# Cross-attention with layer norms, residuals and a block-quantised feed-forward layer

A Trainium2 kernel in raw Bass, and a series of changes to it. Each change is traced through the code, then its result is given.

For each batch the vector and gpsimd engines normalise six chunks of tokens, the tensor engine transposes and projects them, and sync DMAs stack high and low fp16 parts into `KA` and `QA`. Eight attention units follow, each with sixteen key steps: `scores` fills `STB`, the scalar engine exponentiates into `PR`, and `weigh` accumulates in `OB` and `LB`, while row maxima for coming units pass through the `MXB` banks to the vector engine. Each unit ends with a reciprocal of `LB` and a write into `AO`, and the batch closes with the output projection, a second norm, block quantisation and the feed-forward product. The engines are ordered only by counting semaphores, several of which start above zero because a setup memset increments them. Loop bodies compute the awaited counts from the batch, unit and step indices.

## The inputs

The reference program's inputs, by name, type and shape:

~~~text
x: float32 [8, 1024, 512]
ctx_1024: float32 [8, 2048, 512]
mask_BxS2_bf1: bool [8, 2048]
L0_xattn_Wq: float32 [512, 512]
L0_xattn_Wk: float32 [512, 512]
L0_xattn_Wv: float32 [512, 512]
L0_xattn_Wo: float32 [512, 512]
L0_xattn_bo: float32 [512]
L0_xattn_g1: float32 [512]
L0_xattn_b1: float32 [512]
L0_xattn_g2: float32 [512]
L0_xattn_b2: float32 [512]
L0_ffn_weight: float32 [512, 512]
L0_ffn_bias: float32 [512]
~~~

## The kernel

This version passes the check below.

~~~python
from contextlib import ExitStack, contextmanager
import concourse.bass as bass
from concourse import mybir
F32, F16, F8, U8 = mybir.dt.float32, mybir.dt.float16, mybir.dt.float8e4, mybir.dt.uint8
ALU, ACT, AX = mybir.AluOpType, mybir.ActivationFunctionType, mybir.AxisListType
P = 128
HALF = 512
EPS = 1e-5
MASK_K = MASK_Q = 60000.0
MAX_SCALE = 256.0
BLOCK = 32
FP6_MAX, SCALE_MIN = 7.5, 1e-30
FP8_STEP = 64.0
def apart(eng, mark):
    eng.sem_inc(mark, 1)
class Chain:
    def __init__(self, eng, sem, mark):
        self.eng, self.sem, self.mark, self.base, self.n = eng, sem, mark, 0, 0
    def did(self, ins):
        ins.then_inc(self.sem, 1)
        self.n += 1
    def settle(self):
        self.eng.wait_ge(self.sem, self.base + self.n)
    def settle_apart(self):
        self.settle()
        apart(self.eng, self.mark)
    @contextmanager
    def loop(self, count, per):
        with self.eng.Fori(0, count) as i:
            base, n = self.base, self.n
            self.base, self.n = base + n + i * per, 0
            yield i
            assert self.n == per, (self.n, per)
            self.base, self.n = base, n + count * per
def build(nc, x, ctx_in, mask, wqT, wkT, wvT, woT, bo, affine_in, w, wb, out):
    B, T, D = x.shape
    C = ctx_in.shape[1]
    H, HD = 16, D // 16
    CC = D // P
    G = H * HD // P
    J = P // HD
    assert (T, C, D, CC, G, J) == (1024, 2048, 512, 4, 4, 4)
    KT = C // P
    NU = 2 * G
    QT = HALF // P
    CCH, XCH = C // HALF, T // HALF
    NCH = CCH + XCH
    NB = D // BLOCK
    SCALE = float(HD) ** -0.5
    TT = T // P
    mask_dram = nc.dram_tensor("mask_rows", [B, C], F16, kind="Internal").ap()
    with ExitStack() as es:
        sb = lambda name, shape, dt: es.enter_context(nc.sbuf_tensor(name, shape, dt))
        sem = lambda name: es.enter_context(nc.semaphore(name))
        KA = sb("keys_stacked", [P, H * C], F16)
        QA = sb("queries_stacked", [P, NU * J * HALF], F16)
        V = sb("values", [P, KT * D], F32)
        WQ, WK, WV, WO, WD = (sb(f"w{n}T", [P, CC, D], F32) for n in "qkvod")
        R = sb("region", [P, 8192], F32)
        T4 = [R[:, 2048 * i:2048 * i + 2048].rearrange("p (c t) -> p c t", c=CC) for i in range(2)]
        X4 = R[:, 4096:6144].rearrange("p (n d) -> p n d", n=4)
        KS = R[:, 6144:8192].bitcast(F16).rearrange("p (s g t) -> p s g t", s=2, g=G)
        PR = [R[:, 2048 * i:2048 * i + 2048].rearrange("p (j t) -> p j t", j=J) for i in range(2)]
        AO = R[:, 4096:8192]
        AOg = AO.rearrange("p (g t) -> p g t", g=G)
        X1 = R[:, 0:4096].rearrange("p (i d) -> p i d", i=TT)
        XD = [V[:, D * i:D * i + D] for i in range(2)]
        XDT = [V[:, D * (2 + i):D * (3 + i)].rearrange("p (c t) -> p c t", c=CC) for i in range(2)]
        RL = sb("row_sums_inverse", [P, HALF], F32)
        Y8 = RL[:, 0:P].bitcast(F8)
        VR = [sb(f"v_tile{i}", [P, P], F32) for i in range(2)]
        bo_all, wb_all = V[:, 4 * D:5 * D], V[:, 5 * D:6 * D]
        ident = sb("ident", [P, P], F32)
        ones = sb("ones", [P, HD], F32)
        zeros = sb("zeros", [HD, P], F16)
        affine = sb("affine", [P, 4, CC], F32)
        stats = sb("stats", [P, 4, 6], F32)
        mv = sb("mean_var", [P, 4, 2], F32)
        ve = sb("var_eps", [P, 4], F32)
        rs = sb("rstd", [P, 4], F32)
        mhalf = sb("minus_half", [P, 4], F32)
        mpart = sb("max_parts", [P, 2, J * QT, 2], F32)
        nmax = sb("minus_max", [P, 2, J * QT], F32)
        mT = [sb(f"max_rows{i}", [J * QT, P], F16) for i in range(2)]
        amax, qscale, inv64, scale64 = (sb(n, [P, NB], F32) for n in ("amax", "qscale", "inv64", "scale64"))
        PS = es.enter_context(nc.psum_tensor("banks", [P, 8, HALF], F32))
        MXB = [PS[:, 0:2, :], PS[:, 2:4, :]]
        STB = [PS[:, 4, :], PS[:, 5, :]]
        OB, LB = PS[:, 6, :], PS[:, 7, :]
        block_of = lambda c: PS[:, c, :]
        s_w = sem("weights_loaded")
        s_id = sem("ident_steps")
        s_cst = sem("constants_set")
        s_msk = sem("mask_steps")
        s_mdr = sem("mask_rows_stored")
        s_mk = sem("mask_row_loaded")
        s_x = sem("tokens_loaded")
        s_ve = sem("variance_ready")
        s_rs = sem("rstd_ready")
        s_nx = sem("tokens_normalised")
        s_tp = sem("transposed")
        s_te = sem("transposed_copied")
        s_pj = sem("projected")
        s_k1 = sem("high_part_written")
        s_k2 = sem("low_part_written")
        s_vv = sem("values_written")
        s_kd = sem("stacked_rows_stored")
        s_mxf = sem("max_scores_made")
        s_mxd = sem("max_scores_reduced")
        s_nm = sem("maxima_ready")
        s_mt = sem("maxima_transposed")
        s_mc = sem("maxima_copied")
        s_mr = sem("maxima_row_stored")
        s_st = sem("scores_made")
        s_ex = sem("exponentials_made")
        s_pv = sem("pv_steps_done")
        s_vr = sem("v_tile_copied")
        s_on = sem("unit_normalised")
        s_xl = sem("residual_loaded")
        s_xb = sem("residual_biased")
        s_op = sem("out_projected")
        s_x1 = sem("x1_made")
        s_nz = sem("x1_normalised")
        s_fb = sem("x1_biased")
        s_xd = sem("quantised")
        s_tt = sem("quantised_transposed")
        s_tc = sem("quantised_copied")
        s_ff = sem("ffn_done")
        s_y = sem("y_made")
        s_out = sem("out_stored")
        s_dve = sem("vector_chain")
        s_aparts = [sem(f"mark{i}") for i in range(3)]
        blk = es.enter_context(nc.Block())
        @blk.sync
        def _(e):
            e.dma_start(R[0:B, 0:C // 4].bitcast(U8), mask).then_inc(s_w, 16)
            for n, (dst, src) in enumerate(((WK, wkT), (WV, wvT), (WQ, wqT), (WO, woT))):
                e.dma_start(dst[:, :, :], src.rearrange("(c p) n -> p c n", p=P)).then_inc(s_w, 16)
            e.dma_start(affine[:, :, :], affine_in).then_inc(s_w, 16)
            e.dma_start(X4, w.rearrange("(n p) c -> p n c", p=P)).then_inc(s_w, 16)
            e.wait_ge(s_msk, 2)
            e.dma_start(mask_dram, R[0:B, 1024:1024 + C // 2].bitcast(F16)).then_inc(s_mdr, 16)
            e.wait_ge(s_mdr, 16)
            e.wait_ge(s_cst, 2)
            e.wait_ge(s_tt, 4)
            with e.Fori(0, B) as b:
                xb = x[bass.ds(b, 1)].rearrange("a (c n p) d -> p (a c) n d", p=P, n=4)
                cb = ctx_in[bass.ds(b, 1)].rearrange("a (c n p) d -> p (a c) n d", p=P, n=4)
                def load(src, first=False):
                    e.dma_start(X4, src).then_inc(s_x, 16)
                def stack(c):
                    e.wait_ge(s_k2, (b * NCH + c + 1) * G)
                    parts = (0, 0, 1) if c < CCH else (0, 1, 0)
                    for i, part in enumerate(parts):
                        for j in range(J):
                            rows = slice(HD * i, HD * i + HD)
                            dst = KAv[rows, :, j, c * HALF:c * HALF + HALF] if c < CCH else QAv[rows, :, c - CCH, j, :]
                            e.dma_start(dst, KS[HD * j:HD * j + HD, part, :, :]).then_inc(s_kd, 16)
                KAv = KA[:, :].rearrange("p (g j t) -> p g j t", g=G, j=J)
                QAv = QA[:, :].rearrange("p (g q j t) -> p g q j t", g=G, q=2, j=J)
                e.dma_start(KA[3 * HD:3 * HD + 1, :].rearrange("p (h t) -> p h t", h=H),
                            mask_dram[bass.ds(b, 1), :].rearrange("b (o t) -> b o t", o=1)
                            .broadcast_to([1, H, C])).then_inc(s_mk, 16)
                load(cb[:, 0])
                for c in range(NCH):
                    if c + 1 < NCH:
                        e.wait_ge(s_tp, b * (CC * NCH) + CC * (c + 1))
                        load(cb[:, c + 1] if c + 1 < CCH else xb[:, c + 1 - CCH])
                    stack(c)
                with e.Fori(0, NU // 2) as g:
                    for q in range(2):
                        e.wait_ge(s_mc, b * NU + 2 * g + q + 1)
                        e.dma_start(QA[3 * HD + 1:3 * HD + 2, bass.ds((2 * g + q) * J * HALF, J * HALF)]
                                    .rearrange("o (r p) -> o r p", p=P), mT[q][:, :]).then_inc(s_mr, 16)
                e.wait_ge(s_pv, b * (NU * KT) + NU * KT + 2)
                for row, src in ((bo_all, bo), (wb_all, wb)):
                    e.dma_start(row, src.rearrange("(a n) -> a n", a=1).broadcast_to([P, D])).then_inc(s_xl, 16)
                for h in range(2):
                    e.dma_start(X1[:, 4 * h:4 * h + 4, :], xb[:, h]).then_inc(s_xl, 16)
                ob = out[bass.ds(b, 1)].rearrange("a (i p) d -> p (a i) d", p=P)
                for i in range(TT):
                    e.wait_ge(s_y, b * TT + i + 1)
                    e.dma_start(ob[:, i, :], X1[:, i, :]).then_inc(s_out, 16)
                e.wait_ge(s_out, b * (16 * TT) + 16 * TT)
                apart(e, s_aparts[1])
        @blk.gpsimd
        def _(e):
            e.memset(ident[:, :], 0.0).then_inc(s_id, 1)
            e.wait_ge(s_id, 1)
            e.affine_select(out=ident[:, :], in_=ident[:, :], compare_op=ALU.not_equal, fill=1.0, base=0,
                            pattern=[[-1, P]], channel_multiplier=1).then_inc(s_id, 1)
            e.memset(ones[:, :], 1.0).then_inc(s_pv, 2)
            e.memset(zeros[:, :], 0.0).then_inc(s_ex, 2)
            e.memset(mhalf[:, :], -0.5).then_inc(s_mxd, 2)
            e.wait_ge(s_mxd, 2)
            e.memset(KA[3 * HD:3 * HD + 2, :], MAX_SCALE).then_inc(s_cst, 1)
            e.wait_ge(s_cst, 1)
            e.memset(QA[3 * HD:3 * HD + 2, :], MASK_Q).then_inc(s_cst, 1)
            e.wait_ge(s_w, 16 * 7)
            e.tensor_copy(R[0:B, 2048:2048 + C], R[0:B, 0:C // 4].bitcast(U8)).then_inc(s_msk, 1)
            e.wait_ge(s_msk, 1)
            e.tensor_scalar(R[0:B, 1024:1024 + C // 2].bitcast(F16), R[0:B, 2048:2048 + C], MASK_K, -MASK_K,
                            ALU.mult, ALU.add).then_inc(s_msk, 1)
            def rstd(count, n=4):
                e.wait_ge(s_ve, count)
                e.tensor_tensor(rs[:, 0:n], ve[:, 0:n], mhalf[:, 0:n], ALU.pow).then_inc(s_rs, 1)
            per = CCH + 2 * XCH + TT
            with e.Fori(0, B) as b:
                with e.Fori(0, CCH + 2 * XCH) as c:
                    rstd(b * per + c + 1)
                e.wait_ge(s_vv, b * KT + KT)
                apart(e, s_aparts[0])
                with e.Fori(0, G) as g:
                    for q in range(2):
                        with e.Fori(0, KT // 2) as k:
                            for u in range(2):
                                s = b * (NU * KT) + (2 * g + q) * KT + 2 * k + u
                                e.wait_ge(s_pv, s + 1)
                                e.tensor_copy(VR[u][:, :], V[:, bass.ds((2 * k + u) * D + g * P, P)]).then_inc(s_vr, 1)
                e.wait_ge(s_xl, b * 64 + 64)
                for i in range(TT + 1):
                    if i < TT:
                        e.tensor_tensor(X1[:, i, :], X1[:, i, :], bo_all, ALU.add).then_inc(s_xb, 1)
                        rstd(b * per + CCH + 2 * XCH + i + 1, 1)
                    if i > 0:
                        e.wait_ge(s_nz, b * TT + i)
                        e.tensor_tensor(X1[:, i - 1, :], X1[:, i - 1, :], wb_all, ALU.add).then_inc(s_fb, 1)
        @blk.vector
        def _(e):
            ch = Chain(e, s_dve, s_aparts[2])
            def norm_stats(tiles, n, count):
                for i, t in enumerate(tiles):
                    ch.did(e.bn_stats(stats[:, i, :], t))
                ch.settle_apart()
                for i in range(n):
                    ch.did(e.bn_aggr(mv[:, i, :], stats[:, i, :]))
                ch.settle()
                e.tensor_scalar(ve[:, 0:n], mv[:, 0:n, 1], EPS, None, ALU.add).then_inc(s_ve, 1)
                e.wait_ge(s_rs, count)
            def centre(dst, src, i):
                return e.tensor_scalar(dst, src, mv[:, i, 0:1], rs[:, i:i + 1], ALU.subtract, ALU.mult)
            def fp6(t):
                tb = t.rearrange("p (k e) -> p k e", e=BLOCK)
                yb = Y8.rearrange("p (k e) -> p k e", e=BLOCK)
                ch.did(e.tensor_reduce(amax[:, :], tb, AX.X, ALU.max, apply_absolute_value=True))
                ch.settle()
                ch.did(e.tensor_scalar(qscale[:, :], amax[:, :], 1.0 / FP6_MAX, SCALE_MIN, ALU.mult, ALU.max))
                ch.settle()
                ch.did(e.reciprocal(inv64[:, :], qscale[:, :]))
                ch.did(e.tensor_scalar(scale64[:, :], qscale[:, :], FP8_STEP, None, ALU.mult))
                ch.settle()
                ch.did(e.tensor_scalar(inv64[:, :], inv64[:, :], 1.0 / FP8_STEP, None, ALU.mult))
                ch.settle_apart()
                ch.did(e.tensor_tensor(yb, tb, inv64[:, :].rearrange("p (k o) -> p k o", o=1)
                                       .broadcast_to([P, NB, BLOCK]), ALU.mult, saturate=False))
                ch.settle_apart()
                return e.tensor_tensor(tb, yb, scale64[:, :].rearrange("p (k o) -> p k o", o=1)
                                       .broadcast_to([P, NB, BLOCK]), ALU.mult)
            e.wait_ge(s_w, 16 * 7)
            for n in range(4):
                fp6(X4[:, n, :]).then_inc(s_xd, 1)
            per_norm, per_unit, per_tile = 8, 2, 8
            per_batch = CCH * per_norm + XCH * (2 * per_norm + 4) + NU * per_unit + TT * per_tile
            calls = CCH + 2 * XCH + TT
            with ch.loop(B, per_batch) as b:
                def norm(c, twice):
                    tiles = [X4[:, i, :] for i in range(4)]
                    e.wait_ge(s_x, b * (16 * NCH) + 16 * c + 16)
                    k = c if not twice else CCH + 2 * (c - CCH)
                    norm_stats(tiles, 4, b * calls + k + 1)
                    if twice:
                        for i in range(4):
                            ch.did(centre(tiles[i], tiles[i], i))
                        ch.settle()
                        norm_stats(tiles, 4, b * calls + k + 2)
                    for i in range(4):
                        last = centre(tiles[i], tiles[i], i)
                    last.then_inc(s_nx, 1)
                def low_parts(c):
                    for i in range(G):
                        e.wait_ge(s_k1, b * (NCH * G) + G * c + i + 1)
                        e.tensor_tensor(KS[:, 1, i, :], block_of(2 + i), KS[:, 0, i, :],
                                        ALU.subtract).then_inc(s_k2, 1)
                norm(0, False)
                for c in range(NCH):
                    if c + 1 < NCH:
                        norm(c + 1, c + 1 >= CCH)
                    low_parts(c)
                NH = 2 * J * QT * NU
                def max_rows(idx, buf, rows):
                    for r in rows:
                        for h in range(2):
                            e.wait_ge(s_mxf, b * NH + idx + 1)
                            e.tensor_reduce(mpart[:, buf, bass.ds(r, 1), h],
                                            MXB[h], AX.XY, ALU.max).then_inc(s_mxd, 1)
                            idx = idx + 1
                def maxima(buf, n):
                    e.wait_ge(s_mxd, b * NH + first_idx(n) + 2)
                    ch.did(e.tensor_reduce(nmax[:, buf, :], mpart[:, buf, :, :], AX.X, ALU.max, negate=True))
                    ch.settle()
                    e.tensor_scalar(nmax[:, buf, :], nmax[:, buf, :], 1.0 / MAX_SCALE, None, ALU.mult).then_inc(s_nm, 1)
                    e.wait_ge(s_mt, b * NU + n + 1)
                    e.wait_ge(s_mr, 16 * (b * NU + n))
                    e.tensor_copy(mT[buf][:, :], PS[0:J * QT, 3, 0:P]).then_inc(s_mc, 1)
                def first_idx(n):
                    if isinstance(n, int) and n == 0:
                        return 32
                    return 40 + 32 * (n - 1) + 24
                def unit(g, q, last):
                    n = 2 * g + q
                    idx = 40 + 32 * n
                    if not (last and q == 1):
                        with e.Fori(0, J - 1) as k:
                            max_rows(idx + 8 * k, 1 - q, [k * QT + t for t in range(QT)])
                        maxima(1 - q, n + 1)
                        if not last:
                            max_rows(idx + 24, q, [(J - 1) * QT + t for t in range(QT)])
                    e.wait_ge(s_pv, b * (NU * KT) + n * KT + KT + 2)
                    ch.did(e.reciprocal(RL[:, :], LB))
                    ch.settle()
                    e.tensor_tensor(AO[:, bass.ds(n * HALF, HALF)], OB, RL[:, :], ALU.mult).then_inc(s_on, 1)
                max_rows(0, 0, range(J * QT))
                maxima(0, 0)
                max_rows(32, 1, [(J - 1) * QT + t for t in range(QT)])
                with ch.loop(G - 1, 4) as g:
                    unit(g, 0, False)
                    unit(g, 1, False)
                unit(G - 1, 0, True)
                unit(G - 1, 1, True)
                def x1_tile(i):
                    e.wait_ge(s_op, b * TT + i + 1)
                    e.wait_ge(s_xb, b * TT + i + 1)
                    e.tensor_tensor(X1[:, i, :], block_of(i % 2), X1[:, i, :], ALU.add).then_inc(s_x1, 1)
                    e.wait_ge(s_x1, b * TT + i + 1)
                    norm_stats([X1[:, i, :]], 1, b * calls + CCH + 2 * XCH + i + 1)
                    if i >= 2:
                        e.wait_ge(s_tt, 4 + b * TT + i - 1)
                    centre(XD[i % 2], X1[:, i, :], 0).then_inc(s_nz, 1)
                    e.wait_ge(s_nz, b * TT + i + 1)
                    fp6(XD[i % 2]).then_inc(s_xd, 1)
                def y_tile(i):
                    e.wait_ge(s_ff, b * TT + i + 1)
                    e.wait_ge(s_fb, b * TT + i + 1)
                    e.tensor_tensor(X1[:, i, :], block_of(4 + i % 2), X1[:, i, :], ALU.add).then_inc(s_y, 1)
                x1_tile(0)
                for i in range(1, TT):
                    x1_tile(i)
                    y_tile(i - 1)
                y_tile(TT - 1)
        @blk.scalar
        def _(e):
            for n in range(4):
                e.wait_ge(s_tt, n + 1)
                e.activation(WD[:, :, n * P:n * P + P], PS[:, n % 2, :].rearrange("p (c t) -> p c t", c=CC),
                             ACT.Copy).then_inc(s_tc, 1)
            with e.Fori(0, B) as b:
                def turned(c, buf, x_side):
                    for cc in range(CC):
                        e.wait_ge(s_tp, b * (CC * NCH) + CC * c + cc + 1)
                        e.activation(T4[buf][:, cc, :], block_of(cc % 2), ACT.Identity,
                                     bias=affine[:, 2 * x_side + 1, cc:cc + 1],
                                     scale=affine[:, 2 * x_side, cc:cc + 1]).then_inc(s_te, 1)
                def high_parts(c, base):
                    e.wait_ge(s_kd, (b * NCH + c) * (16 * 3 * J))
                    for i in range(G):
                        e.wait_ge(s_pj, b * (8 * CCH + 4 * XCH) + base + i + 1)
                        e.activation(KS[:, 0, i, :], block_of(2 + i), ACT.Copy).then_inc(s_k1, 1)
                def values(c, base):
                    for i in range(4):
                        e.wait_ge(s_pj, b * (8 * CCH + 4 * XCH) + base + 4 + i + 1)
                        e.activation(V[:, bass.ds((4 * c + i) * D, D)], block_of(2 + i), ACT.Copy).then_inc(s_vv, 1)
                turned(0, 0, 0)
                for c in range(NCH):
                    base = 8 * min(c, CCH) + 4 * max(c - CCH, 0)
                    high_parts(c, base)
                    if c + 1 < NCH:
                        turned(c + 1, (c + 1) % 2, int(c + 1 >= CCH))
                    if c < CCH:
                        values(c, base)
                with e.Fori(0, NU * KT // 4) as k:
                    for u in range(4):
                        s = b * (NU * KT) + 4 * k + u
                        e.wait_ge(s_pv, s + 1)
                        for j in range(J):
                            e.wait_ge(s_st, J * s + j + 1)
                            e.activation(PR[u % 2][:, j, :], STB[j % 2], ACT.Exp, scale=SCALE).then_inc(s_ex, 1)
                for i in range(TT):
                    e.wait_ge(s_tt, 4 + b * TT + i + 1)
                    if i >= 2:
                        e.wait_ge(s_ff, b * TT + i - 1)
                    e.activation(XDT[i % 2], block_of(2 + i % 2).rearrange("p (c t) -> p c t", c=CC),
                                 ACT.Copy).then_inc(s_tc, 1)
        @blk.tensor
        def _(e):
            def turn(dst, src):
                for i in range(4):
                    mm = e.transpose(dst[:, i * P:i * P + P], src(i), ident[:, :])
                return mm
            e.wait_ge(s_id, 2)
            for n in range(4):
                e.wait_ge(s_xd, n + 1)
                if n >= 2:
                    e.wait_ge(s_tc, n - 1)
                turn(block_of(n % 2), lambda c: X4[:, n, c * P:c * P + P]).then_inc(s_tt, 1)
            e.wait_ge(s_tc, 4)
            e.wait_ge(s_cst, 2)
            e.wait_ge(s_w, 16 * 7)
            with e.Fori(0, B) as b:
                def turn_chunk(c):
                    e.wait_ge(s_nx, b * NCH + c + 1)
                    for cc in range(CC):
                        k = CC * c + cc
                        if k >= 2:
                            e.wait_ge(s_te, b * (CC * NCH) + k - 1)
                        turn(block_of(cc % 2), lambda i: X4[:, i, cc * P:cc * P + P]).then_inc(s_tp, 1)
                def contract(bank, lhs, rhs):
                    for cc in range(CC):
                        mm = e.matmul(bank, lhs(cc), rhs(cc), start=(cc == 0), stop=(cc == CC - 1))
                    return mm
                turn_chunk(0)
                for c in range(NCH):
                    tok = T4[c % 2]
                    W = WK if c < CCH else WQ
                    e.wait_ge(s_te, b * (CC * NCH) + CC * (c + 1))
                    for i in range(G):
                        if 0 < c <= CCH:
                            e.wait_ge(s_vv, b * KT + 4 * (c - 1) + i + 1)
                        elif c > CCH:
                            e.wait_ge(s_k2, (b * NCH + c - 1) * G + i + 1)
                        contract(block_of(2 + i), lambda cc: W[:, cc, i * P:i * P + P],
                                 lambda cc: tok[:, cc, :]).then_inc(s_pj, 1)
                    if c + 1 < NCH:
                        turn_chunk(c + 1)
                    if c < CCH:
                        for i in range(4):
                            e.wait_ge(s_k2, (b * NCH + c) * G + i + 1)
                            contract(block_of(2 + i), lambda cc: tok[:, cc, i * P:i * P + P],
                                     lambda cc: WV[:, cc, :]).then_inc(s_pj, 1)
                NH = 2 * J * QT * NU
                MXR, STR = 3 * HD + 1, 3 * HD + 2
                def max_row(idx, g, q, j, t):
                    n = 2 * g + q
                    for h in range(2):
                        e.wait_ge(s_mxd, b * NH + idx + h + 1)
                        for k in range(2):
                            mm = e.matmul(MXB[h][:, k, :], QA[0:MXR, bass.ds((n * J + j) * HALF + t * P, P)],
                                          KA[0:MXR, bass.ds((g * J + j) * C + (2 * h + k) * HALF, HALF)],
                                          start=True, stop=True)
                        mm.then_inc(s_mxf, 1)
                def turn_maxima(n, buf):
                    e.wait_ge(s_nm, b * NU + n + 1)
                    e.matmul(PS[0:J * QT, 3, 0:P], nmax[:, buf, :], ident[:, :], start=True, stop=True).then_inc(s_mt, 1)
                def scores(g, q, kt):
                    n = 2 * g + q
                    s = b * (NU * KT) + n * KT + kt
                    for j in range(J):
                        e.wait_ge(s_ex, J * s + j + 1)
                        e.matmul(STB[j % 2], KA[0:STR, bass.ds((g * J + j) * C + kt * P, P)],
                                 QA[0:STR, bass.ds((n * J + j) * HALF, HALF)], start=True, stop=True).then_inc(s_st, 1)
                def weigh(g, q, kt, buf, end):
                    s = b * (NU * KT) + (2 * g + q) * KT + kt
                    e.wait_ge(s_ex, J * s + J + 2)
                    e.wait_ge(s_vr, s + 1)
                    for j in range(J):
                        e.matmul(OB[HD * j:HD * j + HD, :], VR[buf][:, HD * j:HD * j + HD], PR[buf][:, j, :],
                                 start=False, stop=end, skip_group_check=True)
                    for j in range(J):
                        mm = e.matmul(LB[HD * j:HD * j + HD, :], ones[:, :], PR[buf][:, j, :],
                                      start=False, stop=end, skip_group_check=True)
                    mm.then_inc(s_pv, 1)
                def unit(g, q, last):
                    n = 2 * g + q
                    idx = 40 + 32 * n
                    more = not (last and q == 1)
                    e.wait_ge(s_mr, 16 * (b * NU + n) + 16)
                    scores(g, q, 0)
                    e.wait_ge(s_on, b * NU + n)
                    for bank in (OB, LB):
                        e.matmul(bank[:, 0:2], zeros[:, :], zeros[:, 0:2], start=True, stop=False,
                                 skip_group_check=True)
                    ng, nq = (g, 1) if q == 0 else (g + 1, 0)
                    with e.Fori(0, J - 1) as k:
                        for u in range(4):
                            scores(g, q, 4 * k + u + 1)
                            if more:
                                max_row(idx + 8 * k + 2 * u, ng, nq, k, u)
                            weigh(g, q, 4 * k + u, u % 2, False)
                    scores(g, q, KT - 3)
                    weigh(g, q, KT - 4, 0, False)
                    if more:
                        turn_maxima(n + 1, 1 - q)
                    for u in (1, 2, 3):
                        if u < 3:
                            scores(g, q, KT - 3 + u)
                        if not last:
                            for t in ((0,), (1,), (2, 3))[u - 1]:
                                if t == 0:
                                    e.wait_ge(s_mc, b * NU + n + 2)
                                max_row(idx + 24 + 2 * t, g + 1, q, J - 1, t)
                        weigh(g, q, KT - 4 + u, u % 2, u == 3)
                e.wait_ge(s_kd, (b * NCH + NCH) * (16 * 3 * J))
                e.wait_ge(s_mk, b * 16 + 16)
                e.wait_ge(s_vv, b * KT + KT)
                for j in range(J):
                    for t in range(QT):
                        max_row(8 * j + 2 * t, 0, 0, j, t)
                turn_maxima(0, 0)
                e.wait_ge(s_mc, b * NU + 1)
                for t in range(QT):
                    max_row(32 + 2 * t, 0, 1, J - 1, t)
                with e.Fori(0, G - 1) as g:
                    unit(g, 0, False)
                    unit(g, 1, False)
                unit(G - 1, 0, True)
                unit(G - 1, 1, True)
                e.wait_ge(s_on, b * NU + NU)
                for i in range(TT + 1):
                    if i < TT:
                        if i >= 2:
                            e.wait_ge(s_x1, b * TT + i - 1)
                        contract(block_of(i % 2), lambda cc: AOg[:, cc, i * P:i * P + P],
                                 lambda cc: WO[:, cc, :]).then_inc(s_op, 1)
                    if i > 0:
                        k = i - 1
                        e.wait_ge(s_xd, 4 + b * TT + k + 1)
                        if k >= 2:
                            e.wait_ge(s_tc, 4 + b * TT + k - 1)
                        turn(block_of(2 + k % 2), lambda c: XD[k % 2][:, c * P:c * P + P]).then_inc(s_tt, 1)
                        e.wait_ge(s_tc, 4 + b * TT + k + 1)
                        if k >= 2:
                            e.wait_ge(s_y, b * TT + k - 1)
                        contract(block_of(4 + k % 2), lambda cc: XDT[k % 2][:, cc, :],
                                 lambda cc: WD[:, cc, :]).then_inc(s_ff, 1)
def kernel(x, ctx_1024, mask_BxS2_bf1, L0_xattn_Wq, L0_xattn_Wk, L0_xattn_Wv, L0_xattn_Wo, L0_xattn_bo,
           L0_xattn_g1, L0_xattn_b1, L0_xattn_g2, L0_xattn_b2, L0_ffn_weight, L0_ffn_bias):
    import numpy as np
    import concourse.bacc as bacc
    from concourse.bass_utils import run_bass_kernel_spmd
    lay = np.ascontiguousarray
    ins = {
        "x": lay(x), "context": lay(ctx_1024), "mask": lay(mask_BxS2_bf1).view(np.uint8),
        "wqT": lay(np.transpose(L0_xattn_Wq)), "wkT": lay(np.transpose(L0_xattn_Wk)),
        "wvT": lay(np.transpose(L0_xattn_Wv)), "woT": lay(np.transpose(L0_xattn_Wo)), "bo": lay(L0_xattn_bo),
        "affine": lay(np.stack([np.asarray(a).reshape(-1, P).T for a in
                                (L0_xattn_g2, L0_xattn_b2, L0_xattn_g1, L0_xattn_b1)], axis=1)),
        "w": lay(L0_ffn_weight), "wb": lay(L0_ffn_bias),
    }
    nc = bacc.Bacc("TRN2", target_bir_lowering=False, num_devices=1)
    aps = [nc.dram_tensor(f"in_{k}", a.shape, mybir.dt.from_np(a.dtype), kind="ExternalInput").ap()
           for k, a in ins.items()]
    y = nc.dram_tensor("out", ins["x"].shape, F32, kind="ExternalOutput").ap()
    build(nc, *aps, y)
    r = run_bass_kernel_spmd(nc, [{f"in_{k}": a for k, a in ins.items()}], core_ids=[0])
    return r.results[0]["out"]
~~~

## The check

Each version is built for the chip and then run in the instruction-level simulator with its race detector on. The run must end, and the outputs must be finite and agree with the reference within bounds. A version can fail by a data race (a PSUM bank conflict among them), a semaphore race, a deadlock, NaN or inf, wrong values, a read of memory that it has not written, or a refusal by the build. The simulator fills memory that was never written with NaN and refuses most reads of bytes that still belong to an earlier tile.

## Change 1, to the kernel above

~~~diff
--- before.py
+++ after.py
@@ -191,6 +191,7 @@
                             pattern=[[-1, P]], channel_multiplier=1).then_inc(s_id, 1)
             e.memset(ones[:, :], 1.0).then_inc(s_pv, 2)
             e.memset(zeros[:, :], 0.0).then_inc(s_ex, 2)
+            e.memset(VR[0][:, :], 0.0).then_inc(s_on, 1)
             e.memset(mhalf[:, :], -0.5).then_inc(s_mxd, 2)
             e.wait_ge(s_mxd, 2)
             e.memset(KA[3 * HD:3 * HD + 2, :], MAX_SCALE).then_inc(s_cst, 1)
@@ -300,7 +301,8 @@
                     ch.settle()
                     e.tensor_scalar(nmax[:, buf, :], nmax[:, buf, :], 1.0 / MAX_SCALE, None, ALU.mult).then_inc(s_nm, 1)
                     e.wait_ge(s_mt, b * NU + n + 1)
-                    e.wait_ge(s_mr, 16 * (b * NU + n))
+                    if not (isinstance(n, int) and n == 0):
+                        e.wait_ge(s_mr, 16 * (b * NU + n))
                     e.tensor_copy(mT[buf][:, :], PS[0:J * QT, 3, 0:P]).then_inc(s_mc, 1)
                 def first_idx(n):
                     if isinstance(n, int) and n == 0:
@@ -361,7 +363,8 @@
                                      bias=affine[:, 2 * x_side + 1, cc:cc + 1],
                                      scale=affine[:, 2 * x_side, cc:cc + 1]).then_inc(s_te, 1)
                 def high_parts(c, base):
-                    e.wait_ge(s_kd, (b * NCH + c) * (16 * 3 * J))
+                    if c > 0:
+                        e.wait_ge(s_kd, (b * NCH + c) * (16 * 3 * J))
                     for i in range(G):
                         e.wait_ge(s_pj, b * (8 * CCH + 4 * XCH) + base + i + 1)
                         e.activation(KS[:, 0, i, :], block_of(2 + i), ACT.Copy).then_inc(s_k1, 1)
@@ -438,22 +441,25 @@
                                      lambda cc: WV[:, cc, :]).then_inc(s_pj, 1)
                 NH = 2 * J * QT * NU
                 MXR, STR = 3 * HD + 1, 3 * HD + 2
-                def max_row(idx, g, q, j, t):
-                    n = 2 * g + q
-                    for h in range(2):
-                        e.wait_ge(s_mxd, b * NH + idx + h + 1)
-                        for k in range(2):
-                            mm = e.matmul(MXB[h][:, k, :], QA[0:MXR, bass.ds((n * J + j) * HALF + t * P, P)],
-                                          KA[0:MXR, bass.ds((g * J + j) * C + (2 * h + k) * HALF, HALF)],
-                                          start=True, stop=True)
-                        mm.then_inc(s_mxf, 1)
+                def max_half(idx, g, q, j, t, h):
+                    e.wait_ge(s_mxd, b * NH + idx + h + 1)
+                    for k in range(2):
+                        mm = e.matmul(MXB[h][:, k, :], QA[0:MXR, bass.ds(((2 * g + q) * J + j) * HALF + t * P, P)],
+                                      KA[0:MXR, bass.ds((g * J + j) * C + (2 * h + k) * HALF, HALF)],
+                                      start=True, stop=True)
+                    mm.then_inc(s_mxf, 1)
+                def max_row(*row):
+                    max_half(*row, 0)
+                    max_half(*row, 1)
                 def turn_maxima(n, buf):
                     e.wait_ge(s_nm, b * NU + n + 1)
                     e.matmul(PS[0:J * QT, 3, 0:P], nmax[:, buf, :], ident[:, :], start=True, stop=True).then_inc(s_mt, 1)
-                def scores(g, q, kt):
+                def scores(g, q, kt, row=None):
                     n = 2 * g + q
                     s = b * (NU * KT) + n * KT + kt
                     for j in range(J):
+                        if row and j >= 2:
+                            max_half(*row, j - 2)
                         e.wait_ge(s_ex, J * s + j + 1)
                         e.matmul(STB[j % 2], KA[0:STR, bass.ds((g * J + j) * C + kt * P, P)],
                                  QA[0:STR, bass.ds((n * J + j) * HALF, HALF)], start=True, stop=True).then_inc(s_st, 1)
@@ -474,16 +480,14 @@
                     more = not (last and q == 1)
                     e.wait_ge(s_mr, 16 * (b * NU + n) + 16)
                     scores(g, q, 0)
-                    e.wait_ge(s_on, b * NU + n)
+                    e.wait_ge(s_on, b * NU + n + 1)
                     for bank in (OB, LB):
                         e.matmul(bank[:, 0:2], zeros[:, :], zeros[:, 0:2], start=True, stop=False,
                                  skip_group_check=True)
                     ng, nq = (g, 1) if q == 0 else (g + 1, 0)
                     with e.Fori(0, J - 1) as k:
                         for u in range(4):
-                            scores(g, q, 4 * k + u + 1)
-                            if more:
-                                max_row(idx + 8 * k + 2 * u, ng, nq, k, u)
+                            scores(g, q, 4 * k + u + 1, (idx + 8 * k + 2 * u, ng, nq, k, u) if more else None)
                             weigh(g, q, 4 * k + u, u % 2, False)
                     scores(g, q, KT - 3)
                     weigh(g, q, KT - 4, 0, False)
~~~

The change adds a `VR[0]` memset that increments `s_on`, raises the wait in the tensor engine's `unit`, skips first `s_mr` and `s_kd` waits, and splits `max_row` to interleave halves into `scores`. Two things are to be checked: whether the `max_half` order matches the vector engine's reductions, and whether the `s_on` wait before the output projection covers the last unit's `AO` write.

In `scores` a row issues half 0 at `j = 2` and half 1 at `j = 3`, and the loop passes `idx + 8 * k + 2 * u` for `u` 0 to 3. `max_rows` walks four rows of two halves from `idx + 8 * k`. `s_mxd` starts at 2, so half m, waiting for m + 1, needs m - 1 reductions; the last of those read the same `MXB` pair. Both sequences agree.

`s_on` now holds 1 plus finished units, so the raised wait counts exactly n units. The projection's `b * NU + NU` counts only seven. Tiles 0 and 1 read columns written by `q = 0` units, the last being unit 6, whose increment also follows the final reads of banks 0 and 1. From `i = 2` the wait on `s_x1` follows unit 7's `AO` write on the vector FIFO, and only tiles 4 to 7 read that unit's columns.

The skipped `s_mr` and `s_kd` counts were awaited by the tensor engine in the previous batch, and the vector and scalar engines then waited on its `s_pv` and `s_st`.

Verdict: it passes the check.

Result: the version passed the check.

## Change 2, on top of change 1

~~~diff
--- before.py
+++ after.py
@@ -191,7 +191,6 @@
                             pattern=[[-1, P]], channel_multiplier=1).then_inc(s_id, 1)
             e.memset(ones[:, :], 1.0).then_inc(s_pv, 2)
             e.memset(zeros[:, :], 0.0).then_inc(s_ex, 2)
-            e.memset(VR[0][:, :], 0.0).then_inc(s_on, 1)
             e.memset(mhalf[:, :], -0.5).then_inc(s_mxd, 2)
             e.wait_ge(s_mxd, 2)
             e.memset(KA[3 * HD:3 * HD + 2, :], MAX_SCALE).then_inc(s_cst, 1)
@@ -301,8 +300,7 @@
                     ch.settle()
                     e.tensor_scalar(nmax[:, buf, :], nmax[:, buf, :], 1.0 / MAX_SCALE, None, ALU.mult).then_inc(s_nm, 1)
                     e.wait_ge(s_mt, b * NU + n + 1)
-                    if not (isinstance(n, int) and n == 0):
-                        e.wait_ge(s_mr, 16 * (b * NU + n))
+                    e.wait_ge(s_mr, 16 * (b * NU + n))
                     e.tensor_copy(mT[buf][:, :], PS[0:J * QT, 3, 0:P]).then_inc(s_mc, 1)
                 def first_idx(n):
                     if isinstance(n, int) and n == 0:
@@ -363,8 +361,7 @@
                                      bias=affine[:, 2 * x_side + 1, cc:cc + 1],
                                      scale=affine[:, 2 * x_side, cc:cc + 1]).then_inc(s_te, 1)
                 def high_parts(c, base):
-                    if c > 0:
-                        e.wait_ge(s_kd, (b * NCH + c) * (16 * 3 * J))
+                    e.wait_ge(s_kd, (b * NCH + c) * (16 * 3 * J))
                     for i in range(G):
                         e.wait_ge(s_pj, b * (8 * CCH + 4 * XCH) + base + i + 1)
                         e.activation(KS[:, 0, i, :], block_of(2 + i), ACT.Copy).then_inc(s_k1, 1)
@@ -454,12 +451,10 @@
                 def turn_maxima(n, buf):
                     e.wait_ge(s_nm, b * NU + n + 1)
                     e.matmul(PS[0:J * QT, 3, 0:P], nmax[:, buf, :], ident[:, :], start=True, stop=True).then_inc(s_mt, 1)
-                def scores(g, q, kt, row=None):
+                def scores(g, q, kt):
                     n = 2 * g + q
                     s = b * (NU * KT) + n * KT + kt
                     for j in range(J):
-                        if row and j >= 2:
-                            max_half(*row, j - 2)
                         e.wait_ge(s_ex, J * s + j + 1)
                         e.matmul(STB[j % 2], KA[0:STR, bass.ds((g * J + j) * C + kt * P, P)],
                                  QA[0:STR, bass.ds((n * J + j) * HALF, HALF)], start=True, stop=True).then_inc(s_st, 1)
@@ -480,14 +475,16 @@
                     more = not (last and q == 1)
                     e.wait_ge(s_mr, 16 * (b * NU + n) + 16)
                     scores(g, q, 0)
-                    e.wait_ge(s_on, b * NU + n + 1)
+                    e.wait_ge(s_on, b * NU + n)
                     for bank in (OB, LB):
                         e.matmul(bank[:, 0:2], zeros[:, :], zeros[:, 0:2], start=True, stop=False,
                                  skip_group_check=True)
                     ng, nq = (g, 1) if q == 0 else (g + 1, 0)
                     with e.Fori(0, J - 1) as k:
                         for u in range(4):
-                            scores(g, q, 4 * k + u + 1, (idx + 8 * k + 2 * u, ng, nq, k, u) if more else None)
+                            scores(g, q, 4 * k + u + 1)
+                            if more:
+                                max_row(idx + 8 * k + 2 * u, ng, nq, k, u)
                             weigh(g, q, 4 * k + u, u % 2, False)
                     scores(g, q, KT - 3)
                     weigh(g, q, KT - 4, 0, False)
~~~

The change removes the `VR[0]` memset, restores the unconditional `s_mr` and `s_kd` waits and the earlier `s_on` count, and calls `max_row` after `scores` again, keeping `max_half`. Two things are to be checked: whether each `s_on` wait counts exactly the units whose `OB` and `LB` have been read, and whether `max_row` issues both halves with the `s_mxd` and `s_mxf` counts the vector engine expects.

With the memset gone, the only increment of `s_on` is on the vector engine's write of `AO`, one per unit. That `tensor_tensor` reads `OB` and comes after `ch.settle()` on the reciprocal of `LB`. The tensor engine's unit n waits for `b * NU + n`, which is every earlier unit, before the `zeros` matmuls restart both banks. The projection waits for `b * NU + NU`, all eight. Each wait counts exactly the units it needs.

`max_row(*row)` hands five values to `max_half` with 0 and then 1. Each half waits for `s_mxd` at `idx + h + 1`, issues two matmuls into its `MXB` pair, and adds one to `s_mxf` on the second. The vector engine awaits `idx + 1` and steps `idx` by one. Per batch the rows give 32 and 8 halves before the units, 24 in each of seven units and 8 in each of six tails: 256, which is `NH`.

The restored `s_mr` and `s_kd` waits for the first unit and chunk count only DMAs of earlier batches, which depend on nothing later.

Verdict: it passes the check.

Result: the version passed the check.

## Change 3, on top of change 1

~~~diff
--- before.py
+++ after.py
@@ -494,13 +494,14 @@
                     if more:
                         turn_maxima(n + 1, 1 - q)
                     for u in (1, 2, 3):
+                        rows = [] if last else [(idx + 24 + 2 * t, g + 1, q, J - 1, t) for t in ((0,), (1,), (2, 3))[u - 1]]
+                        if u == 1 and not last:
+                            e.wait_ge(s_mc, b * NU + n + 2)
                         if u < 3:
-                            scores(g, q, KT - 3 + u)
-                        if not last:
-                            for t in ((0,), (1,), (2, 3))[u - 1]:
-                                if t == 0:
-                                    e.wait_ge(s_mc, b * NU + n + 2)
-                                max_row(idx + 24 + 2 * t, g + 1, q, J - 1, t)
+                            scores(g, q, KT - 3 + u, rows[0] if rows else None)
+                        else:
+                            for row in rows:
+                                max_row(*row)
                         weigh(g, q, KT - 4 + u, u % 2, u == 3)
                 e.wait_ge(s_kd, (b * NCH + NCH) * (16 * 3 * J))
                 e.wait_ge(s_mk, b * 16 + 16)
@@ -517,7 +518,7 @@
                     unit(g, 1, False)
                 unit(G - 1, 0, True)
                 unit(G - 1, 1, True)
-                e.wait_ge(s_on, b * NU + NU)
+                e.wait_ge(s_on, b * NU + NU + 1)
                 for i in range(TT + 1):
                     if i < TT:
                         if i >= 2:
~~~

The change passes rows of the tail steps into `scores`, moves the `s_mc` wait ahead of those scores, and raises the `s_on` wait before the output projection by one. Two things are to be checked: whether that `s_on` wait covers every `AO` write including the last unit's, and whether the `s_mc` wait can be met and still precedes the first `MXB[1]` write after `turn_maxima`.

`s_on` starts at 1 from the `VR[0]` memset and gains one with each unit's `AO` write. After unit 7 of batch b it stands at `b * NU + NU + 1`, exactly the raised count. Of the other engines' counts, unit 7 on the vector engine awaits only `s_pv`, from `weigh` steps issued before the projection, so the wait is met, and all eight `AO` slices are written when the first tile reads them.

`turn_maxima(n + 1, 1 - q)` is issued just before the tail, and at `u == 1` the wait asks for `s_mc` at n + 2 within the batch. The copy behind that count needs `s_mt` from this `turn_maxima` and `s_mr` at 16(n + 1), which the tensor engine itself awaited on entering the unit. Neither needs the tail's scores, so the wait is met. It precedes `scores` for step 14, whose `j = 3` pass makes the first `MXB[1]` write into bank 3.

The rows then run at offsets 24, 26, 28 and 30, the order in which `max_rows(idx + 24, ...)` reduces them. In the last group `rows` is empty on both sides.

Verdict: it passes the check.

Result: the version passed the check.

## Change 4, to the kernel above

~~~diff
--- before.py
+++ after.py
@@ -191,6 +191,7 @@
                             pattern=[[-1, P]], channel_multiplier=1).then_inc(s_id, 1)
             e.memset(ones[:, :], 1.0).then_inc(s_pv, 2)
             e.memset(zeros[:, :], 0.0).then_inc(s_ex, 2)
+            e.memset(VR[0][:, :], 0.0).then_inc(s_on, 1)
             e.memset(mhalf[:, :], -0.5).then_inc(s_mxd, 2)
             e.wait_ge(s_mxd, 2)
             e.memset(KA[3 * HD:3 * HD + 2, :], MAX_SCALE).then_inc(s_cst, 1)
~~~

The change adds a gpsimd memset of `VR[0]` before the batch loop that increments `s_on` by one. Two things are to be checked: whether the memset of `VR[0]` is ordered before the copies and matmuls that use that tile, and whether each tensor engine wait on `s_on` still implies that the vector engine has read `OB` and `LB` and written `AO` for the unit it counts.

gpsimd issues the `VR[0]` memset before the `mhalf` memset and then waits for `s_mxd` at 2, the completion of that later memset. Its copies into `VR[0]` come inside the batch loop, and `weigh` reads the tile only after `s_vr`. That place holds.

`s_on` now starts at 1, while the tensor engine's unit n still waits for `b * NU + n`. In batch 0, unit 1 waits for 1, which the memset supplies before any unit has finished. Its other waits do not help. `s_mr` at 32 follows the unit 1 maxima copy, and the last `s_mxd` wait, at 72, covers 70 of the 72 reductions issued so far. The vector engine's `e.reciprocal(RL[:, :], LB)` for unit 0 comes after the 72nd, and the `s_ex` waits bind only the scalar engine.

So the `zeros` matmul that restarts `LB`, bank 7, is unordered against that read, and `OB` is equally exposed to the `AO` read. The Trainium skill's page on PSUM states that two engines on one bank and quadrant are not arbitrated, so this is a data race.

Verdict: it fails with a data race.

Result: the version failed with a data race.

~~~text
PsumBankConflict: PSUM bank conflict (core 0): PE WRITE(banks) and the earlier DVE READ(banks) both use PSUM bank 7, partitions 0-31, and nothing orders them: the earlier instruction is DVE instruction #235 and engine PE is only synchronized with DVE instructions through #232. Two engines may not access one 2048-byte PSUM bank within the same 32-partition quadrant at the same time, reads included and whether or not their bytes overlap (here partitions 0-127 on DVE and 0-127 on PE): the bank is one single-ported RAM per partition and the hardware does not arbitrate. On trn2 the NEFF runs to completion and NRT reports TRAINIUM_NC_ERROR_TYPE_PSUM_COLLISION (NRT_EXEC_COMPLETED_WITH_ERR, code 1004), a colliding read can return corrupted data and a colliding Activation or DVE write is mostly dropped; measured for every pairing of a PE write, an Activation read or write and a DVE read or write in one block, clean across quadrants and across banks. Order the two with a semaphore wait, or put them on different banks. (neuron-cc's scheduler fences such pairs, in a pass concourse does not run; Tile serializes the accesses to each PSUM bank.)
[cut]
~~~

## Change 5, to the kernel above

~~~diff
--- before.py
+++ after.py
@@ -356,7 +356,7 @@
             with e.Fori(0, B) as b:
                 def turned(c, buf, x_side):
                     for cc in range(CC):
-                        e.wait_ge(s_tp, b * (CC * NCH) + CC * c + cc + 1)
+                        e.wait_ge(s_tp, 16 * 1 + b * (4 * NCH) + 4 * c + cc + 1)
                         e.activation(T4[buf][:, cc, :], block_of(cc % 2), ACT.Identity,
                                      bias=affine[:, 2 * x_side + 1, cc:cc + 1],
                                      scale=affine[:, 2 * x_side, cc:cc + 1]).then_inc(s_te, 1)
@@ -402,7 +402,6 @@
                 if n >= 2:
                     e.wait_ge(s_tc, n - 1)
                 turn(block_of(n % 2), lambda c: X4[:, n, c * P:c * P + P]).then_inc(s_tt, 1)
-            e.wait_ge(s_tc, 4)
             e.wait_ge(s_cst, 2)
             e.wait_ge(s_w, 16 * 7)
             with e.Fori(0, B) as b:
~~~

The change adds 16 to the `s_tp` count awaited in `turned` and removes the tensor engine's wait for `s_tc` at 4 before the batch loop. Two things are to be checked: whether the scalar engine's copies into `WD` have read banks 0 and 1 before `turn_chunk` writes them, and whether `s_tp` can reach the raised count while `turn_chunk` waits on `s_te`.

The scalar engine copies four transposed weight blocks into `WD`, from banks 0, 1, 0 and 1, raising `s_tc` each time. The tensor engine's last `s_tc` wait left before `turn_chunk(0)` is the one at `n = 3`, for 2, so it knows of two copies. The third copy reads bank 0 and waits only for `s_tt` at 3. `turn_chunk(0)` then writes bank 0 after `s_nx`. That count comes from the vector engine, which depends on sync loads released by `s_tt` and on gpsimd's `s_rs`, never on the third copy. At `cc = 0` there is no `s_te` wait either. The transpose into bank 0 is unordered against the third copy: a PSUM data race.

`s_tp` starts at zero and rises only in `turn_chunk`. Steps 0 and 1 bring it to 2, and step 2 waits for `s_te` at 1. The scalar engine's first `turned` step waits for 16 + 1 = 17 before raising `s_te`, so these two engines would also lock. That second fault shows only when step 2 parks; the bank 0 write of step 0 comes earlier, so the race is met first.

Verdict: it fails with a data race.

Result: the version failed with a data race.

~~~text
PsumBankConflict: PSUM bank conflict (core 0): PE WRITE(banks) and the earlier Activation READ(banks) both use PSUM bank 0, partitions 0-31, and nothing orders them: the earlier instruction is Activation instruction #3 and engine PE is only synchronized with Activation instructions through #2. Two engines may not access one 2048-byte PSUM bank within the same 32-partition quadrant at the same time, reads included and whether or not their bytes overlap (here partitions 0-127 on Activation and 0-127 on PE): the bank is one single-ported RAM per partition and the hardware does not arbitrate. On trn2 the NEFF runs to completion and NRT reports TRAINIUM_NC_ERROR_TYPE_PSUM_COLLISION (NRT_EXEC_COMPLETED_WITH_ERR, code 1004), a colliding read can return corrupted data and a colliding Activation or DVE write is mostly dropped; measured for every pairing of a PE write, an Activation read or write and a DVE read or write in one block, clean across quadrants and across banks. Order the two with a semaphore wait, or put them on different banks. (neuron-cc's scheduler fences such pairs, in a pass concourse does not run; Tile serializes the accesses to each PSUM bank.)
[cut]
~~~

## Change 6, to the kernel above

~~~diff
--- before.py
+++ after.py
@@ -300,7 +300,8 @@
                     ch.settle()
                     e.tensor_scalar(nmax[:, buf, :], nmax[:, buf, :], 1.0 / MAX_SCALE, None, ALU.mult).then_inc(s_nm, 1)
                     e.wait_ge(s_mt, b * NU + n + 1)
-                    e.wait_ge(s_mr, 16 * (b * NU + n))
+                    if not (isinstance(n, int) and n == 0):
+                        e.wait_ge(s_mr, 16 * (b * NU + n))
                     e.tensor_copy(mT[buf][:, :], PS[0:J * QT, 3, 0:P]).then_inc(s_mc, 1)
                 def first_idx(n):
                     if isinstance(n, int) and n == 0:
~~~

The change skips the `s_mr` wait in `maxima` when `n` is the Python integer 0, that is, for the first unit of each batch. Two things are to be checked: whether the guard leaves the wait in place for every other unit, including those with a loop-variable `n`, and whether other waits order the previous batch's DMA reads of `mT[0]` before its next write.

`maxima(0, 0)` is the only call whose second argument is the literal 0. Inside `ch.loop(G - 1, 4)` the argument is `n + 1` built from the loop variable `g`, which is no Python integer, so `isinstance` is false and the wait stays. The unrolled `unit(G - 1, 0, True)` passes 7, an integer other than 0, and keeps it too; the last unit calls no `maxima`. The wait is skipped once per batch, for unit 0 alone.

The last reader of `mT[0]` in a batch is the DMA of unit 6. The tensor engine enters unit 7 behind `s_mr` at `16 * (b * NU + 7) + 16`, all eight DMAs of the batch. Unit 7's `weigh` steps come after that wait and raise `s_pv`. The vector engine's unit 7 waits for `s_pv` at `b * 128 + 130`, which with the start of 2 is every weigh of the batch, and only afterwards reaches the next batch's `maxima(0, 0)`. The DMA's read is finished through that chain before `tensor_copy` writes `mT[0]`. In batch 0 no earlier reader exists.

Verdict: it passes the check.

Result: the version passed the check.

## Change 7, to the kernel above

~~~diff
--- before.py
+++ after.py
@@ -361,7 +361,8 @@
                                      bias=affine[:, 2 * x_side + 1, cc:cc + 1],
                                      scale=affine[:, 2 * x_side, cc:cc + 1]).then_inc(s_te, 1)
                 def high_parts(c, base):
-                    e.wait_ge(s_kd, (b * NCH + c) * (16 * 3 * J))
+                    if c > 0:
+                        e.wait_ge(s_kd, (b * NCH + c) * (16 * 3 * J))
                     for i in range(G):
                         e.wait_ge(s_pj, b * (8 * CCH + 4 * XCH) + base + i + 1)
                         e.activation(KS[:, 0, i, :], block_of(2 + i), ACT.Copy).then_inc(s_k1, 1)
~~~

The change skips the `s_kd` wait in `high_parts` for chunk 0 of every batch and keeps it for later chunks. Two things are to be checked: whether other waits order the previous batch's stacking DMAs out of `KS` before chunk 0 overwrites its high part, and whether the counts awaited for later chunks still cover all stores of the chunk before.

Before any `max_row` of a batch the tensor engine waits for `s_kd` at `(b * NCH + NCH) * (16 * 3 * J)`, all six chunks at 192 each. Its scores and their `s_st` increments follow that wait. The scalar engine awaits `s_st` for each of the batch's 512 exponentials before it reaches the next batch's `high_parts(0, base)`. All stacking DMAs of the previous batch have therefore finished reading `KS` when chunk 0's `ACT.Copy` writes its high part. In batch 0 nothing has read `KS` before.

For `c > 0` the wait is unchanged: `(b * NCH + c) * 192` is every store through chunk c - 1, twelve DMAs of 16 per chunk. `stack(c)` needs `s_k2` for chunk c, which follows `s_k1`, raised by the scalar engine only after this wait, so no store of chunk c can fill the count early. Chunk 0's stores likewise cannot stand in for the earlier batch's, since those were complete before the units ran. Each later wait still covers all stores of the chunk before it.

Verdict: it passes the check.

Result: the version passed the check.
